# A change to a kernel

A Trainium2 kernel in raw Bass. Each change is traced through the code before it is run; then its result is given, and at the end why.

## The inputs

From the reference program:

~~~python
kernel_name = 'mk_gps_d1_gnn_r8_09e7db'
~~~

The reference program's inputs, by name, type and shape:

~~~text
x: float32 [6250, 512]
src: int32 [100000]
dst: int32 [100000]
L0_gnn_W_src: float32 [512, 512]
L0_gnn_b_src: float32 [512]
L0_gnn_W_dst: float32 [512, 512]
L0_gnn_b_dst: float32 [512]
L0_gnn_W_val: float32 [512, 512]
L0_gnn_b_val: float32 [512]
L0_gnn_attn_l: float32 [8, 64]
L0_gnn_attn_r: float32 [8, 64]
L0_mix_Wq: float32 [512, 512]
L0_mix_Wk: float32 [512, 512]
L0_mix_Wv: float32 [512, 512]
L0_mix_Wo: float32 [512, 512]
L0_mix_omega_q: float32 [64, 64]
L0_mix_omega_k: float32 [64, 64]
L0_ffn_gate_w: float32 [1, 512, 8]
L0_ffn_experts: float32 [8, 512, 512]
~~~

## The kernel

This version passes the check below. Parts that the changes do not touch are left out, as marked.

~~~python
import concourse.bass as bass
from concourse import mybir
from contextlib import ExitStack
FP32 = mybir.dt.float32
INT32 = mybir.dt.int32
BF16 = mybir.dt.bfloat16
ALU = mybir.AluOpType
ACT = mybir.ActivationFunctionType
AX = mybir.AxisListType
N, D = 6250, 512
E = 100000
H, F = 8, 64
P = 125
T = N // P
ET = E // P
KC = D // 128
GT = 2 * P
G = N // GT
C = H // 2
NCH = 16
CL = E // NCH
CT = CL // P
X = 8
CAP = N // X
SLOT = 112
XT = 7
XR = SLOT * XT
ROWS = X * XR
RING = 16
# ... lines 30 to 35 stand in the diff
MIDS = ET // TOPS
TB = 4
NB = -(-CT // TB)
# ... lines 39 to 45 left out
class Steps:
    def __init__(self, eng, sem, passed=None):
        self.passed = passed
        self.eng, self.sem, self.base, self.n, self.i, self.per = eng, sem, 0, 0, 0, 0
    def loop(self, i, per):
        if self.per == 0:
            self.base += self.n
        self.n, self.i, self.per = 0, i, per
    def end(self, trips):
        assert self.n == self.per, (self.n, self.per)
        self.base, self.n, self.i, self.per = self.base + trips * self.per, 0, 0, 0
    def done(self, ins, apart=False):
        self.n += 1
        ins.then_inc(self.sem, 1)
        self.eng.wait_ge(self.sem, self.i * self.per + self.base + self.n)
        if apart:
            self.eng.sem_inc(self.passed, 1)
def trips(eng, n, trip):
    trip(0)
    with eng.Fori(1, n) as i:
        trip(i)
def staggered(eng, stages, steps=None, per=0):
# ... lines 68 to 86 left out
def gps_layer(nc, x, srcT, dstT, dst, W_src, b_src, W_dst, b_dst, W_val, b_val, attn_l, attn_r,
              Wq, Wk, Wv, Wo, omega_q, omega_k, gate_w, experts, out):
    ctx = ExitStack()
    with ctx:
        def sb(name, shape, dt=FP32):
            return ctx.enter_context(nc.sbuf_tensor(name, shape, dt))
        def sem(name):
            return ctx.enter_context(nc.semaphore(name))
        def dram(name, shape):
            return nc.dram_tensor(name, shape, FP32, kind="Internal").ap()
        el_tab = dram("el_tab", (N, H))
# ... lines 98 to 100 left out
        er_starts = dram("er_starts", (E, H))
# ... lines 102 to 104 left out
        R1 = sb("R1", [128, 26024])
        R2 = sb("R2", [128, 16384])
        xnT_all = R1[:, 0:KC * N].rearrange("p (k n) -> p k n", k=KC)
# ... lines 108 to 113 left out
        EW = R2[0:P, 0:ET * H].rearrange("p (t h) -> p t h", h=H)
        WS = [R2[:, 6400 + 2048 * i:8448 + 2048 * i].rearrange("p (k n) -> p k n", k=KC) for i in range(4)]
        w_vg, w_k, w_v, w_q = WS
        w_o = WS[0]
        ring = R2[0:P, 6400:6400 + RING * D].rearrange("p (s n) -> p s n", s=RING)
        ELP = R2[0:P, 0:ET * H].rearrange("p (g c h) -> p g c h", c=NCH, h=H)
# ... lines 120 to 138 stand in the diff
        before = sb("before", [128, 128])
        omk = sb("omk", [128, 128])
        omq = sb("omq", [128, 128])
        half2 = sb("half2", [128, 2])
        bval = R2[0:P, 15616:16128]
        welr = R2[:, 16128:16192].rearrange("p (k n) -> p k n", k=KC)
        belr = R2[0:P, 16192:16208]
        gw = sb("gw", [128, KC, X])
        eps = sb("eps", [128, 1])
        kvb = R1[:, 25000:25512].rearrange("p (c n) -> p c n", c=C)
        kob = R1[:, 25512:26024].rearrange("p (c n) -> p c n", c=C)
        blank = R1[0:P, 25000:25000 + XW]
        accd = R2[0:P, 14592:14592 + T * H].rearrange("p (t h) -> p t h", t=T)
        kvacc = sb("kvacc", [128, 2, 258])
        hi_tab = sb("hi_tab", [1, T + 1], INT32)
# ... lines 154 to 168 stand in the diff
        ts2 = wk(3000, 1000)
        ts23 = ts2.rearrange("p (k n) -> p k n", k=KC)
        phi = wk(4000, 1024).rearrange("p (j n) -> p j n", j=2)
# ... lines 172 to 204 left out
        noff = sb("noff", [P, T])
        tb = [sb(f"tb{i}", [P, T]) for i in range(3)]
        sm = sb("sm", [P, 8, X])
        smi = sb("smi", [P, 4, X], INT32)
# ... lines 209 to 213 left out
        ps = ctx.enter_context(nc.psum_tensor("ps", [128, 8, 512], FP32))
        def two(b, rows=128):
            return ps[0:rows, b:b + 2, 0:500]
# ... lines 217 to 223 stand in the diff
            zero_written weights_kept tile_free vals_ready slots_ready onehot_free acc_free welr_ready
            xn_transposed v_ones fq_read kt_psum lq_read vg_psum v_copied fk_read fk_psum kt_copied qt_psum
            phi_ready kv_added kv_psum qt_copied fq_psum kvb_ready phiq_ready qkv_psum seg_t_psum negdst_ready
            f_psum cmp_ready hi_psum weights_ready weights_psum hi_ready msg_ready onehot_ready xT6_ready
            gate_read gate_psum xn2_ready xn2_transposed col_ready col_psum cnt_ready cnt_psum pre_ready
# ... lines 229 to 237 stand in the diff
        xm_out = [sem(f"xm_out{j}") for j in range(2)]
        gathered = [sem(f"gathered{q}") for q in range(PAIRS)]
        xs_loaded = [sem(f"xs_loaded{q}") for q in range(NX)]
        out_written = [sem(f"out_written{q}") for q in range(NX)]
        def rows(tab, t):
            return tab[bass.ds(t * P, P), :]
        block = ctx.enter_context(nc.Block())
        @block.sync
# ... lines 246 to 309 stand in the diff
                eng.dma_start(xT[b], xnT_all[:, :, bass.ds(g * GT, GT)]).then_inc(xT_loaded[b], 16)
            def store_val(g, b):
                for j in range(2):
                    eng.wait_ge(S["vg_read"], 2 * g + j + 1)
                    eng.dma_start(rows(val_tab, 2 * g + j), vout[:, j, :]).then_inc(val_written[j], 16)
            load_xT(0, 0, None)
            def zero_xs(t):
                eng.dma_start(rows(xs_tab, t), blank).then_inc(S["zero_written"], 16)
            def trip(i):
                load_xT(2 * i + 1, 1, 4 * i)
                store_val(2 * i, 0)
                zero_xs(4 * i)
                zero_xs(4 * i + 1)
                load_xT(2 * i + 2, 0, 4 * i + 2)
# ... lines 324 to 330 stand in the diff
            eng.dma_start(xs_tab[N:ROWS, :], blank[0:ROWS - N, :]).then_inc(S["zero_written"], 16)
            eng.wait_ge(S["lq_psum"], G)
# ... lines 333 to 339 stand in the diff
                    eng.wait_ge(xm_out[j], 16 * g)
                    eng.dma_start(xm[0:P, j, :], rows(x, 2 * g + j)).then_inc(xm_in[j], 16)
                for j in range(2):
                    eng.wait_ge(S["xm_ready"], 2 * g + j + 1)
                    eng.dma_start(rows(xm_tab, 2 * g + j), xm[0:P, j, :]).then_inc(xm_out[j], 16)
# ... lines 345 to 347 left out
            eng.wait_ge(S["wo_psum"], 2 * G)
# ... lines 349 to 379 left out
            for e_ in range(X):
                eng.dma_start(exp_w[:, e_, :, :], experts[e_].rearrange(wv4, p=128)).then_inc(S["experts_loaded"], 16)
            eng.wait_ge(S["scattered"], 16 * T)
            eng.wait_ge(S["x1_kept"], 16 * T)
            def trip(i):
                for m in range(2 * XT):
                    n, q, r = 2 * XT * i + m, m % NX, 2 * i + m // NX
                    eng.wait_ge(out_written[q], 16 * r)
                    eng.dma_start(xs[q], xs_tab[bass.ds(n * SLOT, SLOT), :]).then_inc(xs_loaded[q], 16)
            trips(eng, X // 2, trip)
            for q in range(NX):
                eng.wait_ge(out_written[q], 16 * X)
# ... lines 392 to 397 stand in the diff
            for t_ in (ident, halves, half2, before):
                st.done(eng.memset(t_[:, :], 0.0))
# ... lines 400 to 404 left out
            st.done(eng.affine_select(out=ident[:, :], in_=ident[:, :], compare_op=ALU.not_equal, fill=1.0, base=0,
                                      pattern=[[-1, 128]], channel_multiplier=1))
            st.done(eng.affine_select(out=before[:, :], in_=before[:, :], compare_op=ALU.is_ge, fill=1.0, base=0,
                                      pattern=[[-1, 128]], channel_multiplier=1))
            for r in range(2):
# ... lines 410 to 423 stand in the diff
                for t in range(T):
                    eng.indirect_dma_start(out=look[:, w_ * t:w_ * t + w_].bitcast(INT32), out_offset=None, in_=tab_,
# ... lines 426 to 451 stand in the diff
            st.done(eng.memset(one125[:, :], float(P)))
            st.done(eng.memset(zrow[:, :], 0.0))
# ... lines 454 to 456 left out
            eng.sem_inc(S["iota_ready"], 1)
            for j in range(2):
                eng.wait_ge(val_written[j], 16 * G)
            def gather_pair(u):
                for s in range(2):
                    eng.indirect_dma_start(out=ring[:, (2 * u + s) % RING, :], out_offset=None, in_=val_tab[:, :],
                                           in_offset=bass.IndirectOffsetOnAxis(ap=src_i[:, 2 * u + s:2 * u + s + 1], axis=0))\
# ... lines 464 to 490 left out
        def _(pe):
            pe.sem_inc(S["tile_free"], RING)
            pe.sem_inc(S["onehot_free"], 2)
            pe.sem_inc(S["acc_free"], 2)
# ... lines 495 to 529 stand in the diff
            pe.wait_ge(S["elr_ready"], G)
            pe.wait_ge(S["v_ones"], 1)
            def group(g, b, u):
                pe.wait_ge(xT_loaded[b], 16 * (u + 1))
                pe.wait_ge(S["fq_read"], g)
                for c in range(C):
                    for k in range(KC):
                        last = mm(chunk(0, c, 0, GT), w_k[:, k, 128 * c:128 * c + 128], xT[b][:, k, :], k == 0, k == KC - 1)
                last.then_inc(S["kt_psum"], 1)
                pe.wait_ge(S["lq_read"], g)
                def values(j):
                    pe.wait_ge(S["vg_read"], 2 * g + j)
                    for k in range(KC):
                        last = mm(ps[0:P, 2, :], xT[b][:, k, j * P:j * P + P], w_vg[:, k, :], k == 0, k == KC - 1)
                    last.then_inc(S["vg_psum"], 1)
                    pe.wait_ge(S["v_copied"], 2 * g + j)
                    for k in range(KC):
                        last = mm(ps[0:P, 3, :], xT[b][:, k, j * P:j * P + P], w_v[:, k, :], k == 0, k == KC - 1)
# ... lines 548 to 579 left out
            def trip(i):
                group(2 * i, 0, i)
                group(2 * i + 1, 1, i)
# ... lines 583 to 669 left out
            def trip(i):
                pe.wait_ge(S["col_ready"], i + 1)
                mm(ps[0:P, 0, 0:X], ones[0:P, 0:P], sm[:, 0, :]).then_inc(S["col_psum"], 1)
# ... lines 673 to 696 left out
            def product(n, s, e_):
                pe.wait_ge(S["xsT_copied"], n + 1)
                pe.wait_ge(S["y_ready"], max(n - 1, 0) if isinstance(n, int) else n - 1)
                for k in range(KC):
                    last = mm(ps[0:SLOT, 6 + s, :], xsT[s][:, k * SLOT:k * SLOT + SLOT],
                              exp_w[:, bass.ds(e_, 1), k, :].rearrange("p a n -> p (a n)"), k == 0, k == KC - 1)
                last.then_inc(S["y_psum"], 1)
            def trip(i, final=False):
                for m in range(2 * XT):
                    if not (final and m == 2 * XT - 1):
                        turn_xs(i * 2 * XT + m + 1, (m + 1) % 2)
                    product(i * 2 * XT + m, m % 2, 2 * i + m // XT)
# ... lines 709 to 712 left out
            trip(X // 2 - 1, True)
        @block.scalar
# ... lines 715 to 746 stand in the diff
                fn(ts, two(0), ACT.Copy, scale=SCALE).then_inc(S["kt_copied"], 1)
                fn(ts2, two(0), ACT.Square, scale=SCALE).then_inc(S["kt_copied"], 1)
                def v_copy(j):
                    act.wait_ge(S["v_psum"], 2 * g + j + 1)
                    act.wait_ge(S["kv_psum"], g)
                    fn(vext[0:P, j, :, 0:128], ps[0:P, 3, :].rearrange("p (c n) -> p c n", c=C), ACT.Copy).then_inc(S["v_copied"], 1)
                v_copy(0)
                for j in range(2):
                    act.wait_ge(S["fk_read"], 4 * g + 2 * j + 2)
                    fn(phi[0:P, j, :], phi[0:P, j, :], ACT.Exp).then_inc(S["kexp_done"], 1)
# ... lines 757 to 766 left out
            def trip(g):
                group(g)
# ... lines 769 to 796 left out
            def block_onehots(c):
                lo = act.value_load(hi_tab[0:1, bass.ds(c, 1)], min_val=0, max_val=ET // 2 - 1)
                hi = act.value_load(hi_tab[0:1, bass.ds(c + 1, 1)], min_val=0, max_val=ET // 2 - 1)
# ... lines 800 to 804 left out
                fn(iota_f[0:P, :], iota_f[0:P, :], ACT.Identity, bias=one125[0:P, :]).then_inc(S["act_step"], 1)
                act.wait_ge(S["act_step"], 2 * (hi + c) + 2 + c + 1)
# ... lines 807 to 809 left out
            def copy_sums(c, hi):
                act.wait_ge(S["onehot_free"], 2 * (hi + c) + 2 + 2)
                a = c % 2
                fn(acc[:, bass.ds(c, 1), 0:D].rearrange("p a n -> p (a n)"), ps[0:P, bass.ds(2 * a, 1), :].rearrange("p a n -> p (a n)"), ACT.Copy)\
                    .then_inc(S["block_summed"], 1)
# ... lines 815 to 821 stand in the diff
            def last_xn2(c):
                if isinstance(c, int) and c >= T - 4:
                    copy_xn2(c)
            staggered(act, ((0, lambda c: copy_sums(c, block_onehots(c))), (2, deviation2), (4, last_xn2)))
            def trip(i):
                for s in range(2):
                    n = 2 * i + s
                    act.wait_ge(S["xs_transposed"], n + 1)
                    act.wait_ge(S["y_psum"], max(n - 1, 0) if isinstance(n, int) else n - 1)
                    fn(xsT[s], ps[:, 4 + s, 0:KC * SLOT], ACT.Copy).then_inc(S["xsT_copied"], 1)
            trips(act, X * XT // 2, trip)
# ... lines 833 to 868 stand in the diff
                st.done(v.tensor_tensor(out=l3, in0=row, in1=node.unsqueeze(2).to_broadcast([P, T, n]), op=ALU.is_lt))
                st.done(v.tensor_reduce(out=out_, in_=l3, axis=AX.X, op=ALU.add))
            def look_at(n):
# ... lines 872 to 878 stand in the diff
                st.done(v.tensor_copy(slot_g[:, :], start))
                v.sem_inc(S["row_ready"], 1)
            def first_tile():
                v.wait_ge(S["looked_up"], 16 * T)
                below(look_at(MIDS), MIDS, tmp)
                st.done(v.scalar_tensor_tensor(out=start, in0=start, scalar=float(MIDS), in1=tmp, op0=ALU.mult, op1=ALU.add))
                st.done(v.tensor_scalar(start, start, -1.0, 0.0, ALU.add, ALU.max))
                st.done(v.tensor_copy(slot_g[:, :], start))
                v.sem_inc(S["row_ready"], 1)
            def first_edge():
                v.wait_ge(S["looked_up"], 32 * T)
                below(look_at(P), P, tmp)
# ... lines 891 to 900 stand in the diff
                st.done(v.scalar_tensor_tensor(out=start, in0=tmp, scalar=float(1 - NCH * CL), in1=start, op0=ALU.mult, op1=ALU.add))
# ... lines 902 to 928 stand in the diff
            def trip(g):
                st.loop(g, 3)
                def values(j):
                    v.wait_ge(S["vg_psum"], 2 * g + j + 1)
                    v.wait_ge(val_written[j], 16 * g)
                    v.tensor_tensor(out=vout[:, j, :], in0=ps[0:P, 2, :], in1=bval[:, :], op=ALU.add).then_inc(S["vg_read"], 1)
# ... lines 935 to 975 left out
            def add_x(g):
                for j in range(2):
                    v.wait_ge(S["wo_psum"], 2 * g + j + 1)
                    v.wait_ge(xm_in[j], 16 * (g + 1))
                    v.tensor_tensor(out=xm[0:P, j, :], in0=xm[0:P, j, :], in1=ps[0:P, 4 + j, :], op=ALU.add).then_inc(S["xm_ready"], 1)
# ... lines 981 to 987 left out
            add_x(G - 1)
            st.done(v.tensor_reduce(out=same[:, 0:X], in_=ident[:, :].rearrange("q (a b) -> q b a", b=X), axis=AX.X, op=ALU.add))
# ... lines 990 to 995 stand in the diff
            st.done(v.tensor_copy(scan_d, scan_m.bitcast(INT32)))
            v.sem_inc(S["dst_read"], 1)
# ... lines 998 to 1041 left out
            def messages(u):
                for s in range(2):
                    v.wait_ge(S["vals_ready"], 2 * u + s + 1)
                    r3 = ring[:, bass.ds((2 * u + s) % RING, 1), :].rearrange("p a (h f) -> p (a h) f", h=H)
                    w_ = EW[:, bass.ds(2 * u + s, 1), :].rearrange("p a h -> p (a h)").unsqueeze(2).to_broadcast([P, H, F])
                    v.tensor_tensor(out=r3, in0=r3, in1=w_, op=ALU.mult).then_inc(S["msg_ready"], 1)
            def block_messages(c):
                lo = v.value_load(hi_tab[0:1, bass.ds(c, 1)], min_val=0, max_val=ET // 2 - 1)
                hi = v.value_load(hi_tab[0:1, bass.ds(c + 1, 1)], min_val=0, max_val=ET // 2 - 1)
# ... lines 1051 to 1053 left out
            def read_gates(t):
                v.wait_ge(S["gate_psum"], t + 1)
                v.tensor_scalar(gK[:, bass.ds(t * X, X)], ps[0:P, 6, 0:X], 1e-10, None, ALU.max).then_inc(S["gate_read"], 1)
            def slot_of(t):
                return xmb[0:P, bass.ds(t % 4, 1), :].rearrange("p a n -> p (a n)")
# ... lines 1059 to 1065 stand in the diff
                    .then_inc(S["xn2_ready"], 1)
            def make_x1(t):
                v.wait_ge(S["acc_free"], t + 3)
# ... lines 1069 to 1080 left out
                v.tensor_copy(x1_row(t, D, D + 2), mv[0:P, 0, :]).then_inc(S["var_ready"], 1)
# ... lines 1082 to 1095 left out
            def trip(i):
                st.loop(i, 6)
                st.done(v.tensor_tensor(out=te(gB), in0=te(gK), in1=over_e(sa[:, :]), op=ALU.mult))
                st.done(v.tensor_reduce(out=sm[:, 0, :], in_=et(gB), axis=AX.X, op=ALU.add))
                v.sem_inc(S["col_ready"], 1)
                v.wait_ge(S["col_psum"], i + 1)
                st.done(v.reciprocal(sm[:, 2, :], ps[0:P, 0, 0:X]))
                st.done(v.tensor_tensor(out=te(gB), in0=te(gK), in1=over_t(sm[:, 2, :]), op=ALU.mult))
                st.done(v.tensor_reduce(out=sr[:, :], in_=te(gB), axis=AX.X, op=ALU.add))
                st.done(v.reciprocal(sa[:, :], sr[:, :]))
# ... lines 1106 to 1176 left out
            def trip(i, final=False):
                for m in range(2 * XT):
                    n = 2 * XT * i + m
                    if not (final and m + 2 >= 2 * XT):
                        norm_xs(n + 2, m + 2, 2 * i + (m + 2) // XT)
                    finish(n, m)
# ... lines 1183 to 1209 left out
~~~

## The check

Each version is built for the chip and then run in the instruction-level simulator with its race detector on. The run must end, and the outputs must be finite and agree with the reference within bounds. A version can fail by a data race, a semaphore race, a deadlock, NaN or inf, wrong values, a read of memory that it has not written, or a refusal by the build. The simulator fills memory that was never written with NaN and refuses most reads of bytes that still belong to an earlier tile. The race detector takes semaphore waits and drains, with what follows from them, as order. Queue order serves between TensorE's matmuls and transposes, except in the row-tile case below; on another engine it does not order a compute instruction's write after an earlier compute instruction's read, whatever the distance. It also counts as data races, when nothing orders them, two engines on one PSUM bank and 32-partition quadrant, reads included; two matmuls from different row tiles of one tiling mode into one bank and quadrant; and two Pool instructions in which different Q7 cores both read or both write the same 16 partitions, the cores being counted from each operand's start partition. A wait on an engine's compute instruction covers its earlier compute instructions. Most reads of SBUF or PSUM bytes last written under another tensor's name are refused, padding included.

## Change 1, to the kernel above

~~~diff
--- before.py
+++ after.py
@@ -30,6 +30,9 @@
 PAIRS = RING // 2
 BEHIND = 3
 LAG = 5
+NXI = 6
+LOGLAG = 2
+ERAT = 300
 XW = D + 4
 NX = XT
 TOPS = 25
@@ -120,19 +123,20 @@
         ert = R2[0:P, 8448:8448 + ET * H].rearrange("p (g c h) -> p g c h", c=NCH, h=H)
         scan_x = R2[:, 8448:8448 + CL]
         tops = R2[0:P, 14592:14592 + ET].bitcast(INT32)
-        cthr = R2[0:P, 15400:15415]
+        lt_sb = [R2[0:2 * H, 14592 + GT * s_:14592 + GT * s_ + GT] for s_ in range(2)]
         look = R2[0:P, 0:ET * H]
         exp_w = R2[:, 0:X * KC * D].rearrange("p (e k n) -> p e k n", e=X, k=KC)
-        s_wsrc = R1[:, 0:2048].rearrange("p (k n) -> p k n", k=KC)
-        s_wdst = R1[:, 2048:4096].rearrange("p (k n) -> p k n", k=KC)
-        s_prod = R1[:, 4096:6144].rearrange("p (k n) -> p k n", k=KC)
-        s_al = R1[:, 6144:6656]
-        s_ar = R1[:, 6656:7168]
-        s_bs = R1[:, 7168:7680]
-        s_bd = R1[:, 7680:8192]
+        s_wsrc = R2[:, 6400:8448].rearrange("p (k n) -> p k n", k=KC)
+        s_wdst = R2[:, 8448:10496].rearrange("p (k n) -> p k n", k=KC)
+        s_prod = R2[:, 10496:12544].rearrange("p (k n) -> p k n", k=KC)
+        s_al = R2[:, 12544:13056]
+        s_ar = R2[:, 13056:13568]
+        s_bs = R2[:, 13568:14080]
+        s_bd = R2[:, 14080:14592]
         src_i = sb("src_i", [P, ET], INT32)
         dst_i = sb("dst_i", [P, ET], INT32)
         negdst = sb("negdst", [P, ET])
+        elr_all = negdst[:, :].rearrange("p (a t h) -> p a t h", a=2, h=H)
         ident = sb("ident", [128, 128])
         ones = sb("ones", [128, 128])
         halves = sb("halves", [128, 128])
@@ -154,15 +158,13 @@
         work = sb("work", [128, 6400])
         def wk(a, n):
             return work[:, a:a + n]
-        x_in = [wk(1024 * b, 1024).rearrange("p (j n) -> p j n", j=2) for b in range(2)]
-        xn = [wk(2048 + 1024 * b, 1024).rearrange("p (j n) -> p j n", j=2) for b in range(2)]
-        elr_sb = [wk(a_, 32).rearrange("p (j n) -> p j n", j=2) for a_ in (4096, 6200)]
+        x_in = [wk(1024 * b, 1024).rearrange("p (j n) -> p j n", j=2) for b in range(NXI)]
+        ln_st6 = [wk(6144 + 12 * b, 12).rearrange("p (j n) -> p j n", j=2) for b in range(2)]
+        ln_mv = [wk(6168 + 4 * b, 4).rearrange("p (j n) -> p j n", j=2) for b in range(2)]
+        ln_std = [wk(6176 + 2 * b, 2) for b in range(2)]
+        ln_rstd = [wk(6180 + 2 * b, 2) for b in range(2)]
         st6 = wk(4128, 12).rearrange("p (j n) -> p j n", j=2)
         mv = wk(4140, 4).rearrange("p (j n) -> p j n", j=2)
-        std = wk(4144, 2)
-        rstd = wk(4146, 2)
-        xT1 = [wk(4200 + 1000 * b, 1000) for b in range(2)]
-        xT13 = [a_.rearrange("p (k n) -> p k n", k=KC) for a_ in xT1]
         xT = [wk(1000 * b, 1000).rearrange("p (k n) -> p k n", k=KC) for b in range(2)]
         ts = wk(2000, 1000)
         ts3 = ts.rearrange("p (k n) -> p k n", k=KC)
@@ -217,7 +219,7 @@
         def chunk(b, k, lo, n, rows=128):
             return ps[0:rows, b + k // 2, (k % 2) * GT + lo:(k % 2) * GT + lo + n]
         names = """elr_params omega_params xn_ready xnT_ready elr_ready idx_loaded val_params proj_params consts_ready
-            row_ready er_back elr_psum v_psum vg_read lq_psum wo_loaded er_started ert_loaded xm_ready wo_psum
+            row_ready er_tab_written er_zeroed er_ready heads_loaded heads_written el_written pe_passed lt_psum lt_copied ln_var ln_std elr_psum v_psum vg_read lq_psum wo_loaded er_started ert_loaded xm_ready wo_psum
             attn_ready dst_loaded ends_ready ends_written segmax_ready sp_passed xm_back x1_ready x1_kept
             block_summed experts_loaded scattered y_ready xs_normed xs_transposed
             pool_step pool_passed tops_loaded node_ready looked_up starts_moved chunk_er logits_in iota_ready
@@ -229,9 +231,7 @@
             pre_psum gA_ready gT_psum trial_ready trial_psum xsT_copied y_psum act_step var_ready std_ready kexp_done qexp_done el_t_copied dst_read
             er_t_copied shifted dve_step dve_passed dve_misc""".split()
         S = {n: sem(n) for n in names}
-        x_loaded = [sem(f"x_loaded{b}") for b in range(2)]
-        elr_written = [sem(f"elr_written{b}") for b in range(2)]
-        xT_kept = [sem(f"xT_kept{b}") for b in range(2)]
+        x_loaded = [sem(f"x_loaded{b}") for b in range(NXI)]
         xT_loaded = [sem(f"xT_loaded{b}") for b in range(2)]
         val_written = [sem(f"val_written{j}") for j in range(2)]
         xm_in = [sem(f"xm_in{j}") for j in range(2)]
@@ -246,64 +246,41 @@
         def _(sp_):
             eng = sp_
             wv4 = "(k p) n -> p k n"
-            eng.dma_start(s_wsrc, W_src.rearrange(wv4, p=128)).then_inc(S["elr_params"], 16)
-            eng.dma_start(s_wdst, W_dst.rearrange(wv4, p=128)).then_inc(S["elr_params"], 16)
-            for d_, a_ in ((s_al, attn_l.rearrange("h f -> (h f)")), (s_ar, attn_r.rearrange("h f -> (h f)")),
-                           (s_bs, b_src), (s_bd, b_dst)):
-                eng.dma_start(d_, a_.partition_broadcast(128)).then_inc(S["elr_params"], 16)
-            with nc.allow_non_contiguous_dma(reason="small"):
-                eng.dma_start(gw[:, :, :], gate_w.rearrange("o (k p) e -> p (o k) e", p=128)).then_inc(S["omega_params"], 16)
-            def load_x(g, b, used):
-                if used is not None:
-                    eng.wait_ge(S["xn_ready"], used)
-                for j in range(2):
-                    eng.dma_start(x_in[b][0:P, j, :], rows(x, 2 * g + j)).then_inc(x_loaded[b], 16)
-            def keep_xT(g, b):
-                eng.wait_ge(S["xnT_ready"], g + 1)
-                eng.dma_start(xnT_all[:, :, bass.ds(g * GT, GT)], xT13[b]).then_inc(xT_kept[b], 16)
+            def load_x(g):
+                if g >= NXI:
+                    eng.wait_ge(S["xn_transposed"], g - NXI + 1)
+                eng.dma_start(x_in[g % NXI][0:P, :, :], x[g * GT:(g + 1) * GT, :].rearrange("(j p) n -> p j n", p=P)).then_inc(x_loaded[g % NXI], 16)
             el_v = el_tab.rearrange("(t p) h -> p t h", p=P)
             er_v = er_tab.rearrange("(t p) h -> p t h", p=P)
-            def store_logits(g, b):
+            def store_el(g):
                 eng.wait_ge(S["elr_ready"], g + 1)
-                eng.dma_start(el_v[:, bass.ds(2 * g, 2), :], elr_sb[b][0:P, :, 0:H]).then_inc(elr_written[b], 16)
-                eng.dma_start(er_v[:, bass.ds(2 * g, 2), :], elr_sb[b][0:P, :, H:2 * H]).then_inc(elr_written[b], 16)
-            load_x(0, 0, None)
-            def trip(i):
-                load_x(2 * i + 1, 1, 4 * i)
-                keep_xT(2 * i, 0)
-                if not isinstance(i, int):
-                    store_logits(2 * i - 2, 0)
-                load_x(2 * i + 2, 0, 4 * i + 2)
-                keep_xT(2 * i + 1, 1)
-                if not isinstance(i, int):
-                    store_logits(2 * i - 1, 1)
-            trip(0)
-            eng.dma_start(src_i[:, :], srcT).then_inc(S["idx_loaded"], 16)
-            eng.dma_start(dst_i[:, :], dstT).then_inc(S["idx_loaded"], 16)
-            eng.dma_start(bval[:, :], b_val.partition_broadcast(P)).then_inc(S["val_params"], 16)
-            eng.dma_start(w_vg, W_val.rearrange(wv4, p=128)).then_inc(S["val_params"], 16)
-            for w_, m_ in ((w_k, Wk), (w_v, Wv), (w_q, Wq)):
-                eng.dma_start(w_, m_.rearrange(wv4, p=128)).then_inc(S["proj_params"], 16)
-            eng.wait_ge(S["consts_ready"], 1)
-            for o_, m_ in ((omk, omega_k), (omq, omega_q)):
-                for r in range(2):
-                    eng.dma_start(o_[F * r:F * r + F, F * r:F * r + F], m_).then_inc(S["omega_params"], 16)
+                eng.dma_start(el_v[:, 2 * g:2 * g + 2, :], elr_all[:, 0, 2 * g:2 * g + 2, :]).then_inc(S["el_written"], 16)
+            for g in range(NXI):
+                load_x(g)
             with nc.allow_non_contiguous_dma(reason="32-byte rows"):
-                with eng.Fori(1, G // 2) as i:
-                    trip(i)
-                keep_xT(G - 1, 0)
-                for g in range(G - 3, G):
-                    store_logits(g, g % 2)
-                for b in range(2):
-                    eng.wait_ge(elr_written[b], 32 * (G // 2 + 1 - b))
-                eng.wait_ge(S["row_ready"], 4)
-                eng.dma_start(look[:, 0:T * H].rearrange("p (t h) -> p t h", h=H), er_v).then_inc(S["er_back"], 16)
-                eng.dma_start(smi[0:NCH, 0, 0:1], dst.rearrange("(c r) -> c r", c=NCH)[:, 0:1]).then_inc(S["er_back"], 16)
-            for b in range(2):
-                eng.wait_ge(xT_kept[b], 16 * (G // 2 + 1 - b))
-            eng.wait_ge(S["elr_psum"], G)
-            for b in range(2):
-                eng.wait_ge(elr_written[b], 32 * (G // 2 + 1 - b))
+                for g in range(G):
+                    if g + NXI < G:
+                        load_x(g + NXI)
+                    if g >= LOGLAG + 1:
+                        store_el(g - LOGLAG - 1)
+                    if g == 10:
+                        eng.wait_ge(S["consts_ready"], 2)
+                        eng.dma_start(er_starts.rearrange("(p a r) h -> p a (r h)", p=P, a=16),
+                                      blank[:, 0:400].unsqueeze(1).to_broadcast([P, 16, 400])).then_inc(S["er_zeroed"], 16)
+                        eng.wait_ge(S["welr_ready"], 1)
+                        eng.dma_start(w_k, Wk.rearrange(wv4, p=128)).then_inc(S["proj_params"], 16)
+                    if g == 13:
+                        eng.dma_start(w_vg, W_val.rearrange(wv4, p=128)).then_inc(S["val_params"], 16)
+                        eng.dma_start(bval[:, :], b_val.partition_broadcast(P)).then_inc(S["val_params"], 16)
+                        for o_, m_ in ((omk, omega_k), (omq, omega_q)):
+                            for r in range(2):
+                                eng.dma_start(o_[F * r:F * r + F, F * r:F * r + F], m_).then_inc(S["omega_params"], 16)
+                    if g == 16:
+                        for w_, m_ in ((w_v, Wv), (w_q, Wq)):
+                            eng.dma_start(w_, m_.rearrange(wv4, p=128)).then_inc(S["proj_params"], 16)
+                for g in range(G - LOGLAG - 1, G):
+                    store_el(g)
+            eng.wait_ge(S["xnT_ready"], G)
             def load_xT(g, b, used):
                 if used is not None:
                     eng.wait_ge(S["v_psum"], used)
@@ -324,7 +301,12 @@
                 store_val(2 * i + 1, 1)
                 zero_xs(4 * i + 2)
                 zero_xs(4 * i + 3)
-            trips(eng, G // 2, trip)
+            trip(0)
+            eng.wait_ge(S["er_ready"], 1)
+            with nc.allow_non_contiguous_dma(reason="32-byte rows"):
+                eng.dma_start(er_v, elr_all[:, 1, :, :]).then_inc(S["er_tab_written"], 16)
+            with eng.Fori(1, G // 2) as i:
+                trip(i)
             store_val(G - 1, 0)
             for t in range(T - 2, T):
                 zero_xs(t)
@@ -333,7 +315,10 @@
             eng.dma_start(w_o, Wo.rearrange(wv4, p=128)).then_inc(S["wo_loaded"], 16)
             for j in range(2):
                 eng.wait_ge(val_written[j], 16 * G)
-            eng.wait_ge(S["er_started"], 16 * (T + 1))
+            eng.wait_ge(S["er_started"], 16 * T)
+            eng.wait_ge(S["chunk_er"], 16)
+            eng.dma_start(er_starts[0:NCH, :], sm[0:NCH, 0, :]).then_inc(S["heads_written"], 16)
+            eng.wait_ge(S["heads_written"], 16)
             eng.dma_start(R2[0:P, 8448:8448 + ET * H], er_starts.rearrange("(p r) h -> p (r h)", p=P)).then_inc(S["ert_loaded"], 16)
             def trip(g):
                 for j in range(2):
@@ -392,6 +377,10 @@
         @block.gpsimd
         def _(eng):
             st = Steps(eng, S["pool_step"], S["pool_passed"])
+            node, start, nxt = noff[:, :], tb[0][:, :], tb[1][:, :]
+            st.done(eng.iota(node, pattern=[[P, T]], base=0, channel_multiplier=1, allow_small_or_imprecise_dtypes=True))
+            st.done(eng.memset(nxt, float(E)))
+            eng.sem_inc(S["node_ready"], 1)
             for t_ in (omk, omq):
                 st.done(eng.memset(t_[:, :], 0.0))
             eng.sem_inc(S["consts_ready"], 1)
@@ -410,14 +399,6 @@
                 st.done(eng.memset(halves[F * r:F * r + F, F * r:F * r + F], 1.0))
                 st.done(eng.memset(half2[F * r:F * r + F, r:r + 1], 1.0))
             eng.sem_inc(S["consts_ready"], 1)
-            node, start, nxt = noff[:, :], tb[0][:, :], tb[1][:, :]
-            eng.dma_start(tops, dstT[0, :].partition_broadcast(P)).then_inc(S["tops_loaded"], 16)
-            st.done(eng.memset(look, 0.0))
-            eng.dma_start(er_starts.rearrange("(p r) h -> p (r h)", p=P), look).then_inc(S["tops_loaded"], 16)
-            st.done(eng.iota(node, pattern=[[P, T]], base=0, channel_multiplier=1, allow_small_or_imprecise_dtypes=True))
-            st.done(eng.memset(nxt, float(E)))
-            st.done(eng.iota(cthr, pattern=[[CL, NCH - 1]], base=CL, channel_multiplier=0, allow_small_or_imprecise_dtypes=True))
-            eng.sem_inc(S["node_ready"], 1)
             for n, tab_ in enumerate((dstT[0:1, :].rearrange("o (a b) -> (o a) b", b=MIDS), dst.rearrange("(a b) -> a b", b=P))):
                 w_ = tab_.shape[1]
                 eng.wait_ge(S["row_ready"], n + 1)
@@ -426,26 +407,29 @@
                                            in_offset=bass.IndirectOffsetOnAxis(ap=slot_g[:, t:t + 1], axis=0)).then_inc(S["looked_up"], 16)
             eng.wait_ge(S["row_ready"], 3)
             eng.dma_start(start_tab, start).then_inc(S["starts_moved"], 16)
+            eng.wait_ge(S["el_written"], 16 * G)
+            eng.wait_ge(S["idx_loaded"], 32)
+            def gather_logits(lo, hi):
+                for t in range(lo, hi):
+                    eng.indirect_dma_start(out=ELP[:, t % CT, t // CT, :], out_offset=None, in_=el_tab[:, :],
+                                           in_offset=bass.IndirectOffsetOnAxis(ap=src_i[:, t:t + 1], axis=0)).then_inc(S["logits_in"], 16)
+            gather_logits(0, 4)
             eng.wait_ge(S["starts_moved"], 16)
             eng.dma_start(nxt[0:P - 1, :], start_tab[1:P, :]).then_inc(S["starts_moved"], 16)
             eng.dma_start(nxt[P - 1:P, 0:T - 1], start_tab[0:1, 1:T]).then_inc(S["starts_moved"], 16)
-            eng.wait_ge(S["row_ready"], 4)
-            eng.wait_ge(S["er_back"], 32)
+            gather_logits(4, ERAT)
+            eng.wait_ge(S["er_tab_written"], 16)
+            eng.wait_ge(S["heads_loaded"], 16)
             eng.indirect_dma_start(out=sm[0:NCH, 0, :], out_offset=None, in_=er_tab[:, :],
                                    in_offset=bass.IndirectOffsetOnAxis(ap=smi[0:NCH, 0, 0:1], axis=0)).then_inc(S["chunk_er"], 16)
+            eng.wait_ge(S["er_zeroed"], 16)
+            eng.wait_ge(S["row_ready"], 4)
+            eng.wait_ge(S["er_ready"], 1)
             for t in range(T):
                 eng.indirect_dma_start(out=er_starts[:, :], out_offset=bass.IndirectOffsetOnAxis(ap=slot_s[:, t:t + 1], axis=0),
-                                       in_=look[:, t * H:t * H + H], in_offset=None,
+                                       in_=elr_all[:, 1, t, :], in_offset=None,
                                        bounds_check=E - 1, oob_is_err=False).then_inc(S["er_started"], 16)
-            eng.wait_ge(S["chunk_er"], 16)
-            eng.wait_ge(S["er_started"], 16 * T)
-            eng.dma_start(er_starts[0:NCH, :], sm[0:NCH, 0, :]).then_inc(S["er_started"], 16)
-            eng.wait_ge(S["idx_loaded"], 32)
-            for b in range(2):
-                eng.wait_ge(xT_kept[b], 16 * (G // 2 + 1 - b))
-            for t in range(ET):
-                eng.indirect_dma_start(out=ELP[:, t % CT, t // CT, :], out_offset=None, in_=el_tab[:, :],
-                                       in_offset=bass.IndirectOffsetOnAxis(ap=src_i[:, t:t + 1], axis=0)).then_inc(S["logits_in"], 16)
+            gather_logits(ERAT, ET)
             eng.wait_ge(S["xm_ready"], 2 * G)
             eng.wait_ge(S["wo_psum"], 2 * G)
             st.done(eng.iota(iota_f[0:P, :], pattern=[[1, P]], base=0, channel_multiplier=0, allow_small_or_imprecise_dtypes=True))
@@ -495,35 +479,48 @@
             def mm(o, l, r, start=True, stop=True):
                 return pe.matmul(o, l, r, start=start, stop=stop)
             pe.wait_ge(S["consts_ready"], 2)
-            pe.wait_ge(S["welr_ready"], 1)
-            def logits(g, b):
-                pe.wait_ge(S["xnT_ready"], g + 1)
-                pe.wait_ge(S["elr_ready"], g)
-                for j in range(2):
-                    for k in range(KC):
-                        last = mm(ps[0:P, 4, 16 * j:16 * j + 16], xT13[b][:, k, j * P:j * P + P], welr[:, k, :], k == 0, k == KC - 1)
-                last.then_inc(S["elr_psum"], 1)
-            def turn(g, b, copied):
-                if copied is not None:
-                    pe.wait_ge(S["xnT_ready"], copied)
+            def turn(g, s):
+                if not isinstance(g, int) or g >= 2:
+                    pe.wait_ge(S["xnT_ready"], g - 1)
                 for j in range(2):
                     pe.wait_ge(S["xn_ready"], 2 * g + j + 1)
                     for k in range(KC):
-                        last = pe.transpose(chunk(2 * b, k, j * P, P), xn[b][0:P, j, 128 * k:128 * k + 128], ident[0:P, 0:P])
-                    last.then_inc(S["xn_transposed"], 1)
-            turn(0, 0, None)
-            turn(1, 1, None)
-            logits(0, 0)
+                        last = pe.transpose(chunk(2 * (s % 2), k, j * P, P), x_in[s][0:P, j, 128 * k:128 * k + 128], ident[0:P, 0:P])
+                last.then_inc(S["xn_transposed"], 1)
+            def logits(g, s):
+                pe.wait_ge(S["xnT_ready"], g + 1)
+                if not isinstance(g, int) or g >= 2:
+                    pe.wait_ge(S["lt_copied"], g - 1)
+                if isinstance(g, int) and g == 0:
+                    pe.wait_ge(S["welr_ready"], 1)
+                for k in range(KC):
+                    last = mm(ps[0:2 * H, 4 + s, 0:GT], welr[:, k, :], xnT_all[:, k, bass.ds(g * GT, GT)], k == 0, k == KC - 1)
+                last.then_inc(S["lt_psum"], 1)
+            def turn_back(g, s):
+                pe.wait_ge(S["lt_copied"], g + 1)
+                if not isinstance(g, int) or g >= 2:
+                    pe.wait_ge(S["elr_ready"], g - 1)
+                pe.sem_inc(S["pe_passed"], 1)
+                for j in range(2):
+                    last = pe.transpose(ps[0:P, 6 + s, 16 * j:16 * j + 16], lt_sb[s][:, j * P:j * P + P], ident[0:2 * H, 0:2 * H])
+                last.then_inc(S["elr_psum"], 1)
             def trip(i):
-                turn(2 * i, 0, 2 * i - 1)
-                logits(2 * i - 1, 1)
-                turn(2 * i + 1, 1, 2 * i)
-                logits(2 * i, 0)
-            with pe.Fori(1, G // 2) as i:
+                for b in range(NXI):
+                    g = NXI * i + b
+                    turn(g, b)
+                    if not isinstance(g, int) or g >= 1:
+                        logits(g - 1, (b - 1) % 2)
+                    if not isinstance(g, int) or g >= 2:
+                        turn_back(g - 2, b % 2)
+            trip(0)
+            with pe.Fori(1, G // NXI) as i:
                 trip(i)
-            turn(G - 1, 0, G - 2)
+            turn(G - 1, 0)
             logits(G - 2, 1)
+            turn_back(G - 3, 0)
             logits(G - 1, 0)
+            turn_back(G - 2, 1)
+            turn_back(G - 1, 0)
             pe.wait_ge(S["val_params"], 32)
             pe.wait_ge(S["proj_params"], 48)
             pe.wait_ge(S["omega_params"], 80)
@@ -715,32 +712,54 @@
         def _(act):
             st = Steps(act, S["act_step"])
             fn = act.activation
+            wv4 = "(k p) n -> p k n"
+            act.dma_start(tops, dstT[0, :].partition_broadcast(P)).then_inc(S["tops_loaded"], 16)
+            act.dma_start(s_wsrc, W_src.rearrange(wv4, p=128)).then_inc(S["elr_params"], 16)
+            act.dma_start(s_wdst, W_dst.rearrange(wv4, p=128)).then_inc(S["elr_params"], 16)
+            for d_, a_ in ((s_al, attn_l.rearrange("h f -> (h f)")), (s_ar, attn_r.rearrange("h f -> (h f)")),
+                           (s_bs, b_src), (s_bd, b_dst)):
+                act.dma_start(d_, a_.partition_broadcast(128)).then_inc(S["elr_params"], 16)
+            act.dma_start(src_i[:, :], srcT).then_inc(S["idx_loaded"], 16)
+            act.dma_start(dst_i[:, :], dstT).then_inc(S["idx_loaded"], 16)
+            with nc.allow_non_contiguous_dma(reason="small"):
+                act.dma_start(gw[:, :, :], gate_w.rearrange("o (k p) e -> p (o k) e", p=128)).then_inc(S["omega_params"], 16)
+                act.dma_start(smi[0:NCH, 0, 0:1], dst.rearrange("(c r) -> c r", c=NCH)[:, 0:1]).then_inc(S["heads_loaded"], 16)
             act.wait_ge(S["consts_ready"], 2)
-            def deviation(g):
-                for j in range(2):
-                    act.wait_ge(S["var_ready"], 2 * g + j + 1)
-                    fn(std[0:P, j:j + 1], mv[0:P, j, 1:2], ACT.Sqrt, bias=eps[0:P, :]).then_inc(S["std_ready"], 1)
-            def copy_xT(g, b, kept):
-                act.wait_ge(S["xn_transposed"], 2 * g + 2)
-                if kept is not None:
-                    act.wait_ge(xT_kept[b], 16 * kept)
-                    act.wait_ge(S["elr_psum"], 2 * kept - 1 + b)
-                fn(xT1[b], two(2 * b), ACT.Copy).then_inc(S["xnT_ready"], 1)
-            deviation(0)
-            copy_xT(0, 0, None)
-            deviation(1)
-            copy_xT(1, 1, None)
-            deviation(2)
-            with act.Fori(1, G // 2) as i:
-                copy_xT(2 * i, 0, i)
-                deviation(2 * i + 1)
-                copy_xT(2 * i + 1, 1, i)
-                deviation(2 * i + 2)
-            copy_xT(G - 1, 0, G // 2)
-            for b in range(2):
-                act.wait_ge(elr_written[b], 32 * (G // 2 + 1 - b))
-            for b in range(2):
-                act.wait_ge(xT_kept[b], 16 * (G // 2 + 1 - b))
+            def deviation(g, s):
+                act.wait_ge(S["ln_var"], g + 1)
+                fn(ln_std[s][0:P, :], ln_mv[s][0:P, :, 1], ACT.Sqrt, bias=eps[0:P, :]).then_inc(S["ln_std"], 1)
+            def copy_xT(g, s):
+                act.wait_ge(S["xn_transposed"], g + 1)
+                fn(xnT_all[:, :, bass.ds(g * GT, GT)].rearrange("p (b q) n -> p b q n", q=2),
+                   two(2 * s).rearrange("p b (q n) -> p b q n", q=2), ACT.Copy).then_inc(S["xnT_ready"], 1)
+            def copy_lt(g, s):
+                act.wait_ge(S["lt_psum"], g + 1)
+                if not isinstance(g, int) or g >= 2:
+                    act.wait_ge(S["elr_psum"], g - 1)
+                fn(lt_sb[s], ps[0:2 * H, 4 + s, 0:GT], ACT.Copy).then_inc(S["lt_copied"], 1)
+            def copy_logits(g, s):
+                act.wait_ge(S["elr_psum"], g + 1)
+                fn(elr_all[:, :, bass.ds(2 * g, 2), :], ps[0:P, 6 + s, 0:32].rearrange("p (j a h) -> p a j h", j=2, a=2), ACT.Copy)\
+                    .then_inc(S["elr_ready"], 1)
+            def trip(i):
+                for b in range(NXI):
+                    g = NXI * i + b
+                    deviation(g + 1, (b + 1) % 2)
+                    copy_xT(g, b % 2)
+                    if not isinstance(g, int) or g >= 1:
+                        copy_lt(g - 1, (b - 1) % 2)
+                    if not isinstance(g, int) or g >= 2:
+                        copy_logits(g - 2, b % 2)
+            deviation(0, 0)
+            trip(0)
+            with act.Fori(1, G // NXI) as i:
+                trip(i)
+            copy_xT(G - 1, 0)
+            copy_lt(G - 2, 1)
+            copy_logits(G - 3, 0)
+            copy_lt(G - 1, 0)
+            copy_logits(G - 2, 1)
+            copy_logits(G - 1, 0)
             def group(g):
                 act.wait_ge(S["kt_psum"], g + 1)
                 act.wait_ge(S["phiq_ready"], g)
@@ -815,7 +834,7 @@
                 fn(accd[:, bass.ds(c, 1), :].rearrange("p a n -> p (a n)"), ps[0:P, bass.ds(2 * a + 1, 1), 0:H].rearrange("p a n -> p (a n)"), ACT.Copy)\
                     .then_inc(S["acc_free"], 1)
             def deviation2(t):
-                act.wait_ge(S["var_ready"], T + t + 1)
+                act.wait_ge(S["var_ready"], t + 1)
                 fn(stds[0:P, bass.ds(t % 2, 1)], acc[:, bass.ds(t, 1), D + 1:D + 2].rearrange("p a n -> p (a n)"), ACT.Sqrt, bias=eps[0:P, :])\
                     .then_inc(S["std_ready"], 1)
             onehots(0, 0)
@@ -833,36 +852,6 @@
         @block.vector
         def _(v):
             st = Steps(v, S["dve_step"], S["dve_passed"])
-            v.wait_ge(S["elr_params"], 96)
-            for w_, a_, o_ in ((s_wsrc, s_al, 0), (s_wdst, s_ar, H)):
-                st.done(v.tensor_tensor(out=s_prod, in0=w_, in1=a_.unsqueeze(1).to_broadcast([128, KC, D]), op=ALU.mult))
-                st.done(v.tensor_reduce(out=welr[:, :, o_:o_ + H], in_=s_prod.rearrange("p k (h f) -> p k h f", h=H), axis=AX.X, op=ALU.add))
-            for b_, a_, o_ in ((s_bs, s_al, 0), (s_bd, s_ar, H)):
-                st.done(v.tensor_tensor(out=b_, in0=b_, in1=a_, op=ALU.mult))
-                st.done(v.tensor_reduce(out=belr[:, o_:o_ + H], in_=b_[0:P, :].rearrange("p (h f) -> p h f", h=H), axis=AX.X, op=ALU.add))
-            v.sem_inc(S["welr_ready"], 1)
-            def norm(g, b, u):
-                v.wait_ge(x_loaded[b], 32 * (u + 1))
-                for j in range(2):
-                    st.done(v.bn_stats(out=st6[0:P, j, :], in_=x_in[b][0:P, j, :]), apart=True)
-                    v.bn_aggr(out=mv[0:P, j, :], in_=st6[0:P, j, :]).then_inc(S["var_ready"], 1)
-                for j in range(2):
-                    v.wait_ge(S["std_ready"], 2 * g + j + 1)
-                    st.done(v.reciprocal(rstd[0:P, j:j + 1], std[0:P, j:j + 1]))
-                    v.tensor_scalar(xn[b][0:P, j, :], x_in[b][0:P, j, :], mv[0:P, j, 0:1], rstd[0:P, j:j + 1], ALU.subtract, ALU.mult)\
-                        .then_inc(S["xn_ready"], 1)
-            def add_bias(g, b, u):
-                v.wait_ge(S["elr_psum"], g + 1)
-                v.wait_ge(elr_written[b], 32 * u)
-                v.tensor_tensor(out=elr_sb[b][0:P, :, :], in0=ps[0:P, 4, 0:32].rearrange("p (j n) -> p j n", j=2),
-                                in1=belr[:, :].unsqueeze(1).to_broadcast([P, 2, 2 * H]), op=ALU.add).then_inc(S["elr_ready"], 1)
-            def trip(i):
-                st.loop(i, 8)
-                for b in range(2):
-                    v.wait_ge(S["xn_transposed"], 4 * i)
-                    norm(2 * i + b, b, i)
-                    if not isinstance(i, int) or i > 0:
-                        add_bias(2 * i + b - 2, b, i - 1)
             node, start, nxt, tmp = noff[:, :], tb[0][:, :], tb[1][:, :], tb[2][:, :]
             def below(row, n, out_):
                 l3 = look[:, 0:T * n].rearrange("p (t n) -> p t n", n=n)
@@ -872,7 +861,7 @@
                 return look[:, 0:T * n].bitcast(INT32).rearrange("p (t n) -> p t n", n=n)
             def first_top():
                 v.wait_ge(S["node_ready"], 1)
-                v.wait_ge(S["tops_loaded"], 32)
+                v.wait_ge(S["tops_loaded"], 16)
                 top_row = tops.rearrange("p (a b) -> p a b", b=MIDS)[:, :, 0]
                 below(top_row.unsqueeze(1).to_broadcast([P, T, TOPS]), TOPS, start)
                 st.done(v.tensor_scalar(start, start, -1.0, 0.0, ALU.add, ALU.max))
@@ -891,10 +880,9 @@
                 st.done(v.scalar_tensor_tensor(out=start, in0=start, scalar=float(P), in1=tmp, op0=ALU.mult, op1=ALU.add))
                 v.sem_inc(S["row_ready"], 1)
             def first_row():
-                c3 = look[:, 0:T * (NCH - 1)].rearrange("p (t n) -> p t n", n=NCH - 1)
-                st.done(v.tensor_tensor(out=c3, in0=start.unsqueeze(2).to_broadcast([P, T, NCH - 1]),
-                                        in1=cthr.unsqueeze(1).to_broadcast([P, T, NCH - 1]), op=ALU.is_ge))
-                st.done(v.tensor_reduce(out=tmp, in_=c3, axis=AX.X, op=ALU.add))
+                st.done(v.tensor_scalar(tmp, start, float(CL), None, ALU.is_ge))
+                for c in range(2, NCH):
+                    st.done(v.scalar_tensor_tensor(out=tmp, in0=start, scalar=float(c * CL), in1=tmp, op0=ALU.is_ge, op1=ALU.add))
                 v.wait_ge(S["starts_moved"], 48)
                 st.done(v.tensor_tensor(out=nxt, in0=start, in1=nxt, op=ALU.is_lt))
                 st.done(v.tensor_scalar(start, start, float(NCH), float(-E), ALU.mult, ALU.add))
@@ -902,27 +890,57 @@
                 st.done(v.tensor_tensor(out=start, in0=start, in1=nxt, op=ALU.mult))
                 st.done(v.tensor_scalar(slot_s[:, :], start, float(E), None, ALU.add))
                 v.sem_inc(S["row_ready"], 1)
+            def stats(g, b, u):
+                v.wait_ge(x_loaded[b % NXI], 16 * (u + 1))
+                for j in range(2):
+                    st.done(v.bn_stats(out=ln_st6[b % 2][0:P, j, :], in_=x_in[b % NXI][0:P, j, :]), apart=True)
+                    last = v.bn_aggr(out=ln_mv[b % 2][0:P, j, :], in_=ln_st6[b % 2][0:P, j, :])
+                last.then_inc(S["ln_var"], 1)
+            def norm(g, b):
+                s_ = b % 2
+                v.wait_ge(S["ln_std"], g + 1)
+                st.done(v.reciprocal(ln_rstd[s_][0:P, :], ln_std[s_][0:P, :]))
+                for j in range(2):
+                    x_ = x_in[b][0:P, j, :]
+                    v.tensor_scalar(x_, x_, ln_mv[s_][0:P, j, 0:1], ln_rstd[s_][0:P, j:j + 1], ALU.subtract, ALU.mult)\
+                        .then_inc(S["xn_ready"], 1)
+            def fold_logit_weights():
+                v.wait_ge(S["elr_params"], 96)
+                for w_, a_, o_ in ((s_wsrc, s_al, 0), (s_wdst, s_ar, H)):
+                    st.done(v.tensor_tensor(out=s_prod, in0=w_, in1=a_.unsqueeze(1).to_broadcast([128, KC, D]), op=ALU.mult))
+                    st.done(v.tensor_reduce(out=welr[:, :, o_:o_ + H], in_=s_prod.rearrange("p k (h f) -> p k h f", h=H), axis=AX.X, op=ALU.add))
+                for b_, a_, o_ in ((s_bs, s_al, 0), (s_bd, s_ar, H)):
+                    st.done(v.tensor_tensor(out=b_, in0=b_, in1=a_, op=ALU.mult))
+                    st.done(v.tensor_reduce(out=belr[:, o_:o_ + H], in_=b_[0:P, :].rearrange("p (h f) -> p h f", h=H), axis=AX.X, op=ALU.add))
+                st.done(v.tensor_tensor(out=belr[:, 0:H], in0=belr[:, 0:H], in1=belr[:, H:2 * H], op=ALU.add))
+                v.sem_inc(S["welr_ready"], 1)
+            def add_bias():
+                v.wait_ge(S["elr_ready"], G)
+                er_ = elr_all[:, 1, :, :]
+                v.tensor_tensor(out=er_, in0=er_, in1=belr[:, 0:H].unsqueeze(1).to_broadcast([P, T, H]), op=ALU.add).then_inc(S["er_ready"], 1)
+            def trip(i):
+                if not isinstance(i, int):
+                    st.loop(i, 3 * NXI)
+                for b in range(NXI):
+                    g = NXI * i + b
+                    stats(g + 1, b + 1, i + (b + 1) // NXI)
+                    norm(g, b)
+                    if isinstance(g, int) and g == 1:
+                        fold_logit_weights()
+            first_top()
+            stats(0, 0, 0)
             trip(0)
-            st.end(1)
-            first_top()
-            st.n -= 8
-            trip(1)
-            st.end(2)
-            for step_, lo_, hi_ in ((first_tile, 2, 6), (first_edge, 6, 11), (first_row, 11, G // 2)):
-                st.n -= 8 * lo_
-                with v.Fori(lo_, hi_) as i:
-                    trip(i)
-                st.end(hi_)
-                step_()
-            v.wait_ge(S["xn_transposed"], 2 * G - 2)
-            norm(G - 1, 0, G // 2)
-            for g in range(G - 3, G):
-                add_bias(g, g % 2, g // 2)
-            for b in range(2):
-                v.wait_ge(elr_written[b], 32 * (G // 2 + 1 - b))
-            v.wait_ge(S["elr_psum"], G)
-            for b in range(2):
-                v.wait_ge(xT_kept[b], 16 * (G // 2 + 1 - b))
+            st.n -= 3 * NXI
+            with v.Fori(1, G // NXI - 1) as i:
+                trip(i)
+            st.end(G // NXI - 1)
+            first_tile()
+            trip(G // NXI - 1)
+            norm(G - 1, 0)
+            add_bias()
+            first_edge()
+            first_row()
+            v.wait_ge(S["xn_transposed"], G)
             v.memset(vext[:, :, :, 128:129], 1.0).then_inc(S["v_ones"], 1)
             v.wait_ge(S["val_params"], 32)
             v.wait_ge(S["consts_ready"], 2)
@@ -990,6 +1008,8 @@
             for a_ in (8, 16, 32, 64):
                 st.done(v.tensor_copy(same[:, a_:2 * a_], same[:, 0:a_]))
             v.wait_ge(S["idx_loaded"], 32)
+            v.wait_ge(S["er_started"], 16 * T)
+            v.wait_ge(S["er_tab_written"], 16)
             st.done(v.tensor_scalar(negdst[:, :], dst_i[:, :], -1.0, None, ALU.mult))
             v.sem_inc(S["negdst_ready"], 1)
             v.wait_ge(S["dst_loaded"], 16 * NCH)
@@ -1059,7 +1079,7 @@
             def x1_row(t, lo, hi):
                 return acc[:, bass.ds(t, 1), lo:hi].rearrange("p a n -> p (a n)")
             def norm_x1(t):
-                v.wait_ge(S["std_ready"], T + t + 1)
+                v.wait_ge(S["std_ready"], t + 1)
                 st.done(v.reciprocal(x1_row(t, D + 1, D + 2), stds[0:P, bass.ds(t % 2, 1)]))
                 v.wait_ge(S["xn2_transposed"], t)
                 v.tensor_scalar(xn2b[0:P, :], x1_row(t, 0, D), x1_row(t, D, D + 1), x1_row(t, D + 1, D + 2), ALU.subtract, ALU.mult)\
~~~

### Trace

1. The hunks, in order.
   - Constants NXI=6, LOGLAG=2 and ERAT=300 are added.
   - `cthr` goes. `lt_sb` takes R2 rows 0:16, columns 14592:15092. The `s_*` staging moves from R1 to R2 6400:14592. `elr_all` views `negdst`.
   - `work` gets six `x_in` slots and small `ln_*` tiles. `xn`, `xT1` and `elr_sb` go.
   - Semaphore names are added, `x_loaded` becomes six, and `elr_written` and `xT_kept` go.
   - Sync: new load loop, `store_el`, zeroing of `er_starts` from `blank`, and parameter loads. `er_tab` is written after `trip(0)`, and the chunk heads are written.
   - Pool: iota first; gathers split at 4 and 300; the scatter reads `elr_all`.
   - TensorE: transposes to banks 0-3, transposed logits to banks 4-5, transposes back to banks 6-7.
   - ScalarE: parameter DMAs and all PSUM copies.
   - VectorE: in-place norm, weight folding, `add_bias`, `first_row` without `look`.
   - The `negdst` write gains waits; `var_ready` and `std_ready` lose the offset T.

2. Space: `x_in` ends at 6144. `ln_st6` fills 6144:6168, `ln_mv` 6168:6176, `ln_std` 6176:6180, `ln_rstd` 6180:6184, inside 6400. `elr_all` is 2·50·8=800, equal to ET. No tensor grows.

3. Do the loads match their waits? G=25 and G//NXI=4, so trips 0-3 cover g=0..23 and the tail covers 24. `stats(24)` runs at i=3, b=5 with slot 0 and u=4, waiting for 80. Slot 0 receives g=0,6,12,18,24, five loads of 16, which is 80. At i=1, b=2, `stats(9)` uses slot 3, u=1, value 32, from g=3 and 9. `load_x(6)` waits `xn_transposed` 1, which the last transpose of g=0 raises. Reuse is ordered.

4. Step counts: each b has two `bn_stats` and one reciprocal, 18 per trip. Trip 0 also has nine fold steps. `st.n -= 18` puts the base at total−18, so i=1 starts at the total. `st.end(3)` adds 54, matching trips 0, 1 and 2. Trip 3 is static. The counts agree.

5. Can a small tile be overwritten early? `stats(g+2)` follows `norm(g)`, which waited `ln_std` g+1. ScalarE raised that after `ln_var`, so the aggregate's read and the Sqrt's read are finished. The waited `bn_stats` comes after the `tensor_scalar` of g, so its completion covers that read before `bn_aggr` writes `ln_mv`. `ln_std` is rewritten only after `ln_var` g+3, behind the reciprocal. Closed.

6. PSUM banks: at g=2, `turn` writes banks 0-1 after `xnT_ready` 1. `logits(2)` writes bank 4 after `lt_copied` 1. `turn_back(2)` writes bank 6 after `elr_ready` 1. In trip 1, b=0, `logits(5,1)` uses (−1)%2=1 and g=5 is odd. The tail gives `logits(23,1)`, `turn_back(22,0)`, `logits(24,0)`, `turn_back(23,1)`, `turn_back(24,0)`. All parities fit. `lt_sb[s]` is rewritten only after `elr_psum` g−1, the transpose of g−2. The later phase waits `elr_ready` G, behind every ScalarE copy.

7. Shapes: the logit product has K=128, M=16, N=250 in one bank. The transpose back takes [16,125] to [125,16] with a 16×16 identity. The (a j h) order matches `elr_all`. The Trainium skill's PSUM page lets ScalarE read PSUM; every write by it goes to SBUF.

8. Does `lt_sb` race with `tops`? The first copy follows `lt_psum` 1. `logits(0)` waits `welr_ready`, which VectorE raises after `first_top` has read `tops`. Ordered. Does `w_k` overwrite `s_wdst`? Its DMA waits `welr_ready`, as do all later weight loads by queue position after that wait.

9. Startup cycle? PE `logits(0)` comes after `turn(1)`, which needs `norm(1)`. The fold comes after `norm(1)` and needs only ScalarE's DMAs. `norm(1)` needs `deviation(1)`, issued in g=0. Sync at g=10 waits for two events already independent of it. No cycle.

10. Pool path: `row_ready` 3 follows the last use of `look`, and `first_row` no longer touches it, so early ELP gathers are safe. `el_written` 400 makes the table complete. `starts_moved` rises 16, then 48, and the two later copies are issued before gather 4, so `first_row` can finish. `er_tab_written` needs Sync's `trip(0)`, which needs VectorE past `first_row`; that does not need the waiting Pool. Closed.

11. `er_starts`: zeroing covers 125·16·50=100000 rows. Scatters wait `er_zeroed`, `row_ready` 4 and `er_ready`. Heads wait 16·T scatters and `chunk_er`. The reload waits `heads_written`. `negdst` waits the scatters and `er_tab_written`; Pool waited `el_written` before the scatters, so all `elr_all` reads are covered.

12. Values: el has no bias, while er gets both folded biases; their sum is unchanged. `first_row` counts 15 thresholds, c=1..15, as before. Parameter totals are 32, 48 and 80, matching the waits.

13. `blank` is now read by the `er_starts` DMA. Its memset is not printed; the only left-out lines before `consts_ready` 2 are 400-404, and that is the awaited value. `kvb` shares columns 25000:25512. Is its write ordered after this DMA? Only Pool waits `er_zeroed`, and the writer of `kvb` and its waits are left out. The skill's DMA page says completions on one issuing engine are not FIFO. This stays an open exposure, not a shown fault.

14. Removed waits: the `xT_kept` and `elr_written` users are gone. Load into `xT` follows `xnT_ready` G, and `vext` follows `xn_transposed` G, both after all reads of `x_in`. `deviation2` and `norm_x1` start from zero together, as the layer norm now uses its own semaphores.

15. Forecast: the printed lines close every pipeline, count and lifetime except the `blank`/`kvb` reuse, whose deciding lines are unprinted. The riskiest new access that does close is the scatter from `elr_all` in `negdst`, held by `v.wait_ge(S["er_started"], 16 * T)`. A pass is likelier, with a data race as the main alternative.

Verdict before the run: it passes the check (chance of passing: 66 in 100).

### Result

The version passed the check. It also gave the right result on a Trainium2 chip.

## Why change 1 passed

A near version failed with a data race:

~~~text
PsumBankConflict: PSUM bank conflict (core 0): PE WRITE(ps) and the earlier Activation READ(ps) both use PSUM bank 6, partitions 0-31, and nothing orders them: the earlier instruction is Activation instruction #21 and engine PE is only synchronized with Activation instructions through #20.
Prior Instruction I-10545 : ACT Activation wait:S[elr_psum]>=1 out=[dt.float32@negdst_set:[[800, 125], [400, 2], [1, 16]]] in=[dt.float32@ps_set+3072:[[4096, 125], [8, 2], [16, 2], [1, 8]], 0, 1, 0] func=ActivationFunctionType.Copy  update:S[elr_ready]++1
[cut]
~~~

From that version to this one:

~~~diff
--- before.py
+++ after.py
@@ -503,5 +503,5 @@
                 pe.sem_inc(S["pe_passed"], 1)
                 for j in range(2):
-                    last = pe.transpose(ps[0:P, 6, 32 * s + 16 * j:32 * s + 16 * j + 16], lt_sb[s][:, j * P:j * P + P], ident[0:2 * H, 0:2 * H])
+                    last = pe.transpose(ps[0:P, 6 + s, 16 * j:16 * j + 16], lt_sb[s][:, j * P:j * P + P], ident[0:2 * H, 0:2 * H])
                 last.then_inc(S["elr_psum"], 1)
             def trip(i):
@@ -740,5 +740,5 @@
             def copy_logits(g, s):
                 act.wait_ge(S["elr_psum"], g + 1)
-                fn(elr_all[:, :, bass.ds(2 * g, 2), :], ps[0:P, 6, 32 * s:32 * s + 32].rearrange("p (j a h) -> p a j h", j=2, a=2), ACT.Copy)\
+                fn(elr_all[:, :, bass.ds(2 * g, 2), :], ps[0:P, 6 + s, 0:32].rearrange("p (j a h) -> p a j h", j=2, a=2), ACT.Copy)\
                     .then_inc(S["elr_ready"], 1)
             def trip(i):
~~~

The tightest place is the transpose back against ScalarE's copy of the previous group. `turn_back(g, s)` waits `lt_copied` g+1 and, from g=2, `elr_ready` g-1. ScalarE issues `copy_lt` of g just before `copy_logits` of g-1, so neither wait reaches that copy: `copy_logits` of g-2 is finished while that of g-1 may still be reading PSUM.

This version survives because the target is `ps[0:P, 6 + s, 16 * j:16 * j + 16]` and the copy reads `ps[0:P, 6 + s, 0:32]`. Neighbouring groups have opposite `s`, so they use banks 6 and 7. The same bank returns two groups later, where the wait on g-1 covers the old read.

The near version put both parities in bank 6, at columns `32 * s`. The columns were disjoint, the bank was not. Its message names a PE write and Activation instruction #21, a read of bank 6 that waits `elr_psum` >= 1, with PE synchronized only through #20. That read is the copy of group 0; the PE write is likely the transpose of group 1, which has no `elr_ready` wait because g < 2.

The deciding rule is one engine at a time per bank and 32-partition quadrant, reads included, whatever the columns. The check, the message and the Trainium skill's PSUM page all state it. The page says such a collision raises an error and can corrupt reads on trn2; no chip run of the near version is shown. The passing version also gave the right result on a chip.

The trace in hindsight. Step 6 decided it: it put the transposes back in banks 6 and 7, checked the parities through the tail, and tied reuse to `elr_ready`. It did not say that a one-group lag leaves the previous copy unordered, which is why two banks are needed.

Step 14 holds: the `xT` load is behind `xnT_ready` G, the `vext` memset is behind `xn_transposed` G, and both waits follow all reads of `x_in`. Where `vext` lies is in lines left out, so whether it overlaps `x_in` at all is not shown.

Step 13 rested on left-out lines for the memset of `blank` and the writer of `kvb`. The pass settles that the simulator found neither unwritten bytes nor a race there. Step 12's bias argument relied on the unprinted sum of el and er.

To carry over. When one engine fills PSUM while another drains it and the wait lags by a group, check that groups in flight sit in different banks (or quadrants); disjoint columns of one bank do not separate them.
